# A change to a kernel

A Trainium2 kernel in raw Bass. Each change is traced through the code before it is run; then its result is given, and at the end why.

## The inputs

From the reference program:

~~~python
kernel_name = 'mk_flamingo_gated_d2_seqx_r8_c0b0f7'
~~~

The reference program's inputs, by name, type and shape:

~~~text
x: float32 [64, 64, 256]
ctx_512: float32 [64, 64, 64]
g_xattn: float32 [2]
g_ffn: float32 [2]
L0_ffn_gate_w: float32 [64, 256]
L0_ffn_gu_w: float32 [64, 128, 256]
L0_ffn_dp_w: float32 [64, 256, 64]
L0_ffn_sh_gate_w: float32 [64, 256]
L0_ffn_sh_up_w: float32 [64, 256]
L0_ffn_sh_down_w: float32 [256, 64]
L0_ffn_sh_gate1_w: float32 [1, 256]
L1_xattn_Wc: float32 [256, 256]
L1_xattn_bc: float32 [256]
L1_ffn_w_fc: float32 [1024, 256]
L1_ffn_w_proj: float32 [256, 1024]
~~~

## The kernel

This version passes the check below. Parts that the changes do not touch are left out, as marked.

~~~python
import numpy as np
import concourse.bass as bass
from concourse import mybir
ALU = mybir.AluOpType
ACT = mybir.ActivationFunctionType
AX = mybir.AxisListType
F32 = mybir.dt.float32
F16 = mybir.dt.float16
BF16 = mybir.dt.bfloat16
I32 = mybir.dt.int32
RMAX = bass.bass_isa.ReduceOp.max
P = 128
B, S, H = 64, 64, 256
C = 64
NT = B * S // P
G = 4
E, I = 64, 64
# ... lines 18 to 21 left out
KT = H // P
FF = 1024
NF = FF // P
PW = KT * 2 * P + H
SMW = 4 * 64
EW = 3 * H
SW = KT * P + H
EX1 = E + 1
XW = 2 * H
NHALF = 2
HT = NT // NHALF
HTOK = HT * P
TILES = 192
GT = 4
NG = TILES // GT
NRAW = 3
QT = 4
NQ = NT // QT
NB = NQ // NHALF
NSENT = 2
FRESH = {3: 0, 4: 3}
ALONE = 3
NYA = 4
FIRST_ADD = NG + 4
RS = HTOK + P
XROWS = E * RS + P
YROWS = TILES * P
EPS = 1e-5
FP8_MAX = 448.0
GRID = float(2 ** 20)
FLOOR = 1.5 * 2.0 ** 14
# ... lines 53 to 58 stand in the diff
FD = 4
LAST = NT + 2
LAYERS = ((8, 8), (4, 16))
def const_columns():
    at, out = 0, {}
    for name, width in (("ident", P), ("ones0", 4 * 8), ("ones1", 2 * 4)):
        out[name] = (at, width)
        at += width
    return out, at
def attention_table():
    cols, width = const_columns()
    t = np.zeros((P, width), np.float32)
    r = np.arange(P)[:, None]
    def put(name, block):
        a, w = cols[name]
        t[:, a:a + w] = block.reshape(P, w)
    put("ident", np.eye(P))
    for layer, (nk, d) in enumerate(LAYERS):
        pair = np.arange(nk // 2)[None, :, None]
        head = 2 * pair + (r[:, :, None] >= S)
        put(f"ones{layer}", np.arange(nk)[None, None, :] == head)
# ... lines 80 to 86 stand in the diff
def route_table():
    cols, width = route_columns()
    t = np.zeros((P, width), np.float32)
    r = np.arange(P)[:, None]
    def put(name, block):
        a, w = cols[name]
        t[:, a:a + w] = block
    put("tri", (r < np.arange(P)[None, :]) * 1.0)
    put("ones", np.ones((P, P)))
    put("ident", np.eye(P))
# ... lines 97 to 102 stand in the diff
    at, out = 0, {}
    for name, width in (("tix", TILES), ("t128", TILES), ("thr", HT), ("ebase", 1)):
        out[name] = (at, at + width)
        at += width
    return out, at
def tile_table():
    cols, width = tile_columns()
    t = np.zeros((P, width), np.float32)
    def put(name, block):
        a, z = cols[name]
        t[:, a:z] = block
    put("tix", np.arange(TILES)[None, :])
    put("t128", np.arange(TILES)[None, :] * P + P)
    put("thr", np.arange(HT)[None, :] * P)
    put("ebase", np.minimum(np.arange(P), E - 1)[:, None] * RS + P)
    return t
def mask_table():
    r, out = np.arange(P)[:, None], []
    for nk, d in LAYERS:
        k = np.arange(nk)[None, :]
        own = (r % C) // d == k
        signed = np.where(r < C, r // d == k, -1.0 * (r - C == k))
        out += [np.repeat(m.astype(np.float16), S, axis=1) for m in (own, signed)]
    return np.ascontiguousarray(np.concatenate(out, axis=1)).view(np.float32)
def const_table():
    routes = np.ascontiguousarray(route_table().astype(np.float16)).view(np.float32)
    return np.concatenate([attention_table(), routes, tile_table(), mask_table()], axis=1)
# ... lines 130 to 158 left out
def flamingo_block(nc, x_in, ctx, ctxT, gates, consts, wpairs, wsmall, wshdown, wc_in, bc_in, wfc_in, wproj_in, out):
    sb = lambda name, shape, dt=F32: nc.alloc_sbuf_tensor(name, shape, dt)
    sem = nc.alloc_semaphore
# ... lines 162 to 180 left out
    arena = sb("arena", [P, arena_bytes // 4])
    used = [0]
    def carve(shape, dt=F32):
        n = int(np.prod(shape))
        size = 4 if dt in (F32, I32) else 2
        a = used[0]
        used[0] += -(-n * size // 64) * 16
        assert used[0] <= arena_bytes // 4 - NT * 8, used[0] * 4
        v = arena[:, a:a + -(-n * size // 4)]
        if dt != F32:
            v = v.bitcast(dt)
        if len(shape) == 2:
            v = v.rearrange("p (a b) -> p a b", b=shape[1])
        if len(shape) == 3:
            v = v.rearrange("p (a b c) -> p a b c", b=shape[1], c=shape[2])
        if len(shape) == 4:
            v = v.rearrange("p (a b c d) -> p a b c d", b=shape[1], c=shape[2], d=shape[3])
        return v
    W8 = arena[:, arena_bytes // 4 - NT * 8:].rearrange("p (t k) -> p t k", k=8)
    W0 = C + 8
    KM = carve([2 * 8 * S], F16)
    VD = [carve([2, 4 * W0]) for _ in range(2)]
    lasting = used[0]
    XG = [carve([G, C + W0]) for _ in range(2)]
    after_xg = used[0]
    Q1 = [carve([G, P], F16) for _ in range(2)]
    Q2 = [carve([G, P], F16) for _ in range(2)]
    KD1 = [carve([2, 8 * S], F16) for _ in range(2)]
    KD2 = [carve([2, 8 * S], F16) for _ in range(2)]
    EX = [carve([512]) for _ in range(4)]
    PVS = carve([G, P])
    RC = carve([G, 8])
    ON = [carve([H]) for _ in range(2)]
    ont_at = used[0]
    stage = [(carve([2 * KT, 2, I]), carve([2, H])) for _ in range(2)]
    used[0] = ont_at
    ONT = [carve([KT, P]) for _ in range(2)]
    XD = [carve([H]) for _ in range(2)]
    rcols, RCW = route_columns()
    tcols, TCW = tile_columns()
    used[0] = 0
    TAB = carve([NHALF, 2, TILES], I32)
    late_row = carve([HT, 8], I32)
    gap_at = used[0]
# ... lines 225 to 232 stand in the diff
    mv0, ve0, rs0 = (AM[:, a:a + QT * c].rearrange("p (t c) -> p t c", c=c) for a, c in ((0, 2), (8, 1), (12, 1)))
    own_mr = AM[:, :].rearrange("p (t c) -> p t c", c=2)
    kept = V[:, :, :].rearrange("p b c -> p (b c)")
    kept16 = kept.bitcast(F16)
    in_kept = [kept16[:, QT * XW * n:QT * XW * (n + 1)].rearrange("p (i w) -> p i w", i=QT) for n in range(4)]
    in_stage = arena[:, ont_at:ont_at + QT * XW // 2].bitcast(F16).rearrange("p (i w) -> p i w", i=QT)
    tiles_c = arena[:, ont_at:ont_at + TCW]
    ROW = [in_kept[0], in_kept[1], in_stage, in_kept[0]] + in_kept
    P1 = [arena[:, ont_at + QT * XW // 2:ont_at + QT * XW // 2 + HT * E].rearrange("p (t e) -> p t e", e=E), carve([HT, E])]
    ver_own = carve([HT, 1])
    rows_at = used[0]
    XN = carve([QT, H])
    XT = carve([2 * KT, QT * P], F16)
    LG = carve([QT, E + 1])
    v8, p8 = carve([QT, 8]), carve([QT, 8])
    nv, su, ri = (carve([QT, 1]) for _ in range(3))
    th, sg = ([carve([QT, 1]) for _ in range(2)] for _ in range(2))
    quarter = carve([1])
    MR, EXL = carve([QT, E]), carve([QT, E])
    MK, MS = carve([QT, E], F16), carve([E])
    SUM = [carve([E], F16) for _ in range(2)]
    INN = carve([QT * P])
    SIH, SIL = carve([QT * P], F16), carve([QT * P], F16)
# ... lines 256 to 262 stand in the diff
    RO = carve([NHALF, TILES])
# ... lines 264 to 281 stand in the diff
    R, HS = ([carve([CH]) for _ in range(4)] for _ in range(2))
    CC, UU = ([carve([CH], BF16) for _ in range(4)] for _ in range(2))
    U8 = [carve([NF - FD, CH], BF16) for _ in range(2)]
    assert used[0] <= 4 * 4 * CH
    used[0] = 4 * 4 * CH
    YO = [carve([2 * H]) for _ in range(2)]
# ... lines 288 to 292 left out
    WP = fr[:, 10240:10240 + NF * H]
    wc = fr[:, 22528:23040].rearrange("p (k h) -> p k h", k=KT)
    MINE = [[a[:, 8 * H * n:8 * H * (n + 1)].rearrange("p (k h) -> p k h", k=8) for n in range(2)] for a in (kept, fr[:, 18432:22528])]
# ... lines 296 to 300 left out
    WP8 = hb[:, 10240:10240 + NF * H].rearrange("p (f h) -> p f h", f=NF)
# ... lines 302 to 307 left out
    ident = cv("ident")
    tpb = [bank[n].bitcast(F16)[:, 0:4 * KT * P].rearrange("p (i n t) -> p i n t", i=2, n=2 * KT) for n in range(2)]
    gub = [bank[2 + n] for n in range(2)]
    yb = [[bank[4 + 2 * n + m].rearrange("p (q h) -> p q h", q=2) for m in range(2)] for n in range(2)]
    def tcv(name):
        a, z = tcols[name]
        return tiles_c[:, a:z]
# ... lines 315 to 321 stand in the diff
    sent = [sem(f"sent{i}") for i in range(NSENT)]
    d_fill = sem("d_fill")
    d_ys = [sem(f"d_ys{i}") for i in range(2)]
    d_x, d_kt, d_ctx = ([sem(f"{n}{part}") for part in range(parts)] for n, parts in (("d_x", 3), ("d_kt", 2), ("d_ctx", 2)))
    FIRST = ((0, 8), (8, B))
    PIECES = (FIRST[0],) + tuple((8 + 14 * n, 22 + 14 * n) for n in range(4))
    d_wf = sem("d_wf")
    stored = [sem(f"stored{i}") for i in range(2)]
    kt_hi, kv_ready, tanh_done = sem("kt_hi"), sem("kv_ready"), sem("tanh_done")
    whi_done, wlo_done = sem("whi_done"), sem("wlo_done")
    half_set = sem("half_set")
    side_v = side_s = sem("side")
    lnames = ("stats", "mv", "ve", "rs", "out")
    LNA = {n: sem("ln_" + n) for n in lnames}
    LND = {n: sem("lnd_" + n) for n in lnames}
# ... lines 337 to 340 left out
    A = [{n: sem(f"{n}{layer}") for n in names if layer or n not in later} for layer in range(2)]
# ... lines 342 to 346 left out
    def gu_view(t, at):
        return RW[:, bass.ds(2 * t, 2), at:at + KT * P].rearrange("p e (m i) -> p e m i", i=I)
    def tile_x(t):
        return x[:, bass.ds(t, 1), :].rearrange("p a h -> p (a h)") if not known(t) else x[:, t, :]
    def span(layer, part):
        return (HT * part, HT * (part + 1)) if layer == 0 else (0, NT)
    def attention_shape(layer):
        nk, d = LAYERS[layer]
        return nk, d, nk // 2, C + nk, G * nk * S // 512, nk // 4
    rnames = ("hi", "lo", "tp", "xt", "lg", "top", "ex", "inner", "place", "rk", "small", "split", "gu", "sth", "sih", "sih2", "sdn",
              "xadd", "cn", "table", "est")
# ... lines 358 to 368 stand in the diff
        return len(INNER_STEPS) * b + INNER_STEPS.index(step) + 1
    def place_at(step, b):
        return len(PLACE) * b + PLACE.index(step) + 1
    mnames = ("xd", "gu", "sl", "cb", "in", "ih", "ih2", "il", "dn", "ye", "ya")
    M = {n: sem("m_" + n) for n in mnames}
    NGG = NHALF * NG
# ... lines 375 to 377 left out
    F = {n: sem("f_" + n) for n in fnames}
    with nc.Block() as block:
# ... lines 380 to 383 left out
        def scattered(eng, count):
            for i in range(NSENT):
                eng.wait_ge(sent[i], 16 * 8 // NSENT * count)
        @block.sync
        def _(sp):
            sp.dma_start(cst[:, :], consts[:, 0:CW]).then_inc(d_small, 16)
            sp.dma_start(KM.bitcast(F32), masks(0)).then_inc(d_small, 16)
            sp.dma_start(x[:, 0:4, :], xv[:, 0:4, :]).then_inc(d_x[0], 16)
            for n, g in enumerate(gates):
                sp.dma_start(gate[:, 2 * n:2 * n + 2], g.rearrange("(a d) -> a d", a=1).to_broadcast([P, 2])).then_inc(d_small, 16)
            def keys(part):
                b0, b1 = FIRST[part]
                for half in range(2):
                    sp.dma_start(KF[half * C:(half + 1) * C, b0 * S:b1 * S], ctxT[:, b0 * S:b1 * S]).then_inc(d_kt[part], 16)
            def values(part):
                b0, b1 = FIRST[part]
                for half in range(2):
# ... lines 401 to 413 stand in the diff
            sp.dma_start(x[:, 12:NT, :], xv[:, 12:NT, :]).then_inc(d_x[2], 16)
            sp.wait_ge(half_set, 3)
            def pads(n):
                e0, e1 = E * n // (NPAIR - 2), E * (n + 1) // (NPAIR - 2)
                for h in range(NHALF):
                    pad = xs[h][0:E * RS, :].rearrange("(e r) w -> r e w", r=RS)[0:P]
                    sp.dma_start(pad[:, e0:e1, :], ZERO.unsqueeze(1).to_broadcast([P, e1 - e0, H])).then_inc(d_fill, 16)
# ... lines 421 to 430 stand in the diff
                sp.dma_start(smf.rearrange("p k w -> p (k w)"), wsmall).then_inc(d_route, 16)
            route_constants(0)
            for half in range(2):
                sp.dma_start(shared[half * I:(half + 1) * I, :], wshdown).then_inc(d_route, 16)
            sp.wait_ge(d_route, 16 * 4)
            for n in range(NPAIR - 2):
                pads(n)
            route_constants(1)
# ... lines 439 to 445 stand in the diff
                for half in range(2):
                    sp.dma_start(V[half * S:(half + 1) * S, n * 8:n * 8 + 8, :], ctx[n * 8:n * 8 + 8].rearrange("b t c -> t b c")).then_inc(d_ctx[n > 0], 16)
            def rows(g):
                h, a = g // NG, g % NG * GT
                _, v = nc.values_load_multi_w_load_instructions(TAB[0:1, h, 1, a:a + GT], engines=[sp.engine], min_val=0, max_val=XROWS - P,
                                                                skip_runtime_bounds_check_because="the table's rows all lie inside")
                return v
            def fetch(g):
                v = rows(g)
                if g >= NRAW:
                    sp.wait_ge(R_["tp"], TURNS + 2 * (g - NRAW + 1))
                for q in range(GT):
                    sp.dma_start(RAW[g % NRAW][:, q, :].bitcast(F32), xs[g // NG][bass.ds(v[q], P), :]).then_inc(d_xr[g % 4], 16)
            def store(g):
                sp.wait_ge(M["ye"], g + 1)
                sp.wait_ge(M["ya"], g + 1)
                a = g % NG * GT * P
                sp.dma_start(ys[g // NG][a:a + GT * P, :].rearrange("(p q) h -> p q h", q=GT), YS[g % 2]).then_inc(d_ys[g % 2], 16)
            for g in range(3):
                fetch(g)
            for g in range(NGG + 1):
                if g + 3 == NG:
                    scattered(sp, NT)
# ... lines 469 to 480 left out
            sp.dma_start(KM[:, 0:2 * 4 * S].bitcast(F32), masks(1)).then_inc(d_late, 16)
            sp.dma_start(WF, wfc_in).then_inc(d_wf, 16)
            sp.dma_start(WP, wproj_in).then_inc(d_wf, 16)
            sp.dma_start(wc, wc_in).then_inc(d_late, 16)
            sp.dma_start(bc, bc_in.rearrange("(a d) -> a d", a=1)).then_inc(d_late, 16)
            with sp.Fori(0, NCH) as c:
                for i in range(2):
                    sp.wait_ge(F["y_done"], 2 * c + i + 1)
                    stand_alone(sp, side_s)
                    sp.dma_start(ov[:, bass.ds(c * TPC + 2 * i, 2), :], YO[i].rearrange("p (a h) -> p a h", h=H)).then_inc(stored[i], 16)
# ... lines 491 to 493 left out
        def _(pool):
# ... lines 495 to 504 left out
            def rstd(slots, mean_var, shifted, dst, l, n, count):
                pool.tensor_tensor(shifted[:, slots, :], mean_var[:, slots, 1:2], epsilon[:, :].unsqueeze(1).to_broadcast([P, count, 1]), ALU.add).then_inc(l["ve"], 1)
                pool.wait_ge(l["ve"], n)
                pool.tensor_tensor(dst[:, slots, :], shifted[:, slots, :], neghalf[:, :].unsqueeze(1).to_broadcast([P, count, 1]), ALU.pow).then_inc(l["rs"], count)
            def attention(layer, a):
                nk, d, npair, w, _, _ = attention_shape(layer)
                ones = cv(f"ones{layer}")
                if layer == 0:
                    pool.wait_ge(d_small, 16 * 4)
# ... lines 514 to 520 left out
                for j in range(2):
                    for b in range(2):
                        pool.tensor_copy(VD[j][:, b, 0:npair * w].rearrange("p (n w) -> p n w", w=w)[:, :, C:w],
                                         ones.rearrange("p (n k) -> p n k", k=nk)).then_inc(a["vd_set"], 1)
                def step(t, j):
# ... lines 526 to 537 left out
                    if layer == 0 and inside(t, 0, HT):
                        for n in (2 * t, 2 * t + 1):
                            pool.wait_ge(whi_done, 2 * n + 2)
                            pool.tensor_tensor(gu_view(n, SW), stage[n % 2][0].rearrange("p m e i -> p e m i"), gu_view(n, 0), ALU.subtract).then_inc(wlo_done, 1)
                            pool.wait_ge(wlo_done, 2 * n + 1)
                            stand_alone(pool, side_v)
                            pool.tensor_tensor(RW[I:P, 2 * n:2 * n + 2, KT * P:SW], stage[n % 2][1][I:P],
                                               RW[I:P, 2 * n:2 * n + 2, KT * P:SW], ALU.subtract).then_inc(wlo_done, 1)
                            pool.wait_ge(wlo_done, 2 * n + 2)
# ... lines 547 to 557 left out
            def gather(n):
# ... lines 559 to 563 left out
                pool.indirect_dma_start(MINE[t // HT][t % 2][:, k, :], None, ys[t // HT],
                                        bass.IndirectOffsetOnAxis(ap=idx[:, t, k:k + 1], axis=0)).then_inc(d_ya[n % NYA], 16)
            attention(0, A[0])
            for part in range(NHALF):
# ... lines 568 to 570 left out
                for b in range(1, ALONE):
                    own = slice(QT * b, QT * (b + 1))
                    pool.wait_ge(LNA["mv"], seen + QT * (b + 1))
                    deviations(*(v[:, own, :] for v in (mvr, ver, rsr)), QT)
                for t in range(HT * part, HT * (part + 1)):
                    b, i = t // QT, t % QT
                    if t == HT * part + 2:
                        own = slice(QT * ALONE, HT)
# ... lines 579 to 583 left out
                    pool.wait_ge(R_["place"], place_at("index", b))
                    for n in range(t * 8, t * 8 + 8):
                        if n >= NSENT:
                            pool.wait_ge(sent[n % NSENT], 16 * (n // NSENT))
                        pool.indirect_dma_start(xs[part], bass.IndirectOffsetOnAxis(ap=at_row[part][:, t % HT, n % 8:n % 8 + 1], axis=0), ROW[b][:, i, :].bitcast(F32), None).then_inc(sent[n % NSENT], 16)
# ... lines 589 to 595 left out
            for c in range(1, NCH):
# ... lines 597 to 599 left out
                pool.tensor_tensor(ux, ux, cx, ALU.add).then_inc(F["u_done"], 1)
                pool.wait_ge(F["u_done"], c + 1)
                pool.tensor_tensor(X8[:, :, c * CH:(c + 1) * CH], ux.rearrange("p (k t) -> p k t", k=KT),
                                   cx.rearrange("p (k t) -> p k t", k=KT), ALU.subtract).then_inc(F["x8_ready"], 1)
        @block.scalar
        def _(act):
# ... lines 606 to 611 left out
            act.wait_ge(d_small, 16 * 4)
# ... lines 613 to 618 left out
            def attention(layer, a, part=0):
# ... lines 620 to 622 left out
                def blocks(v, half):
                    at = v[half * S:(half + 1) * S, 0, half * d:(half + 1) * d]
                    return bass.AP(at.tensor, at.offset, [list(at.ap[0]), [4 * W0, 2], [w + 2 * d, npair], [1, d]])
# ... lines 626 to 628 left out
                def exps(t, j, u):
                    n = t * 2 * nsc + u
                    back = 4 // (2 * nsc)
                    if past(t, back):
                        act.wait_ge(a["pv_ready"], t - back + 1)
                    act.wait_ge(a["sc_ready"], n + 1)
# ... lines 635 to 644 stand in the diff
                    if within(t):
                        for u in range(nsc):
                            exps(t, j, u)
                    if layer == 0 and part == 0 and within(t):
                        high_weights(2 * t)
                    if within(t):
# ... lines 651 to 662 left out
                    if layer == 1 and within(t - 1):
                        act.wait_ge(a["ont_ready"], t)
                        act.copy(ONT[1 - j], bank[7][:, 0:H].rearrange("p (k t) -> p k t", k=KT)).then_inc(a["onts_ready"], 1)
# ... lines 666 to 671 left out
                    if within(t + 2):
# ... lines 673 to 678 left out
                        for half in range(2):
                            act.copy(blocks(VD[j], half), V[half * S:(half + 1) * S, bass.ds((t + 2) * 2, 2), :]
                                     .rearrange("p b (n r) -> p b n r", r=2 * d)[:, :, :, half * d:(half + 1) * d]).then_inc(a["vd_ready"], 1)
                    if layer == 0 and known(t) and -1 <= t < 3:
                        high_keys(t + 2)
                    if layer == 1 and within(t - 3):
                        act.wait_ge(F["tp_ready"], t - 2)
                        act.copy(XF[:, :, bass.ds((t - 3) * P, P)], bank[0][:, 0:H].rearrange("p (k t) -> p k t", k=KT)).then_inc(F["xf_ready"], 1)
# ... lines 687 to 693 left out
            def high(b):
                act.wait_ge(LNA["out"], HT * (b // NB + 1) + QT * (b + 1))
                if b in FRESH:
                    scattered(act, QT * (FRESH[b] + 1))
                act.copy(ROW[b][:, :, 0:H], XN).then_inc(R_["hi"], 1)
# ... lines 699 to 706 left out
            def shared_gate(b):
# ... lines 708 to 710 left out
                act.activation(INN[0:I], bank[5][0:I, :], ACT.Tanh, scale=0.5).then_inc(R_["sth"], 1)
            def exps_of(b):
                act.wait_ge(R_["top"], top_at("negated", b))
                if b >= 1:
                    act.wait_ge(R_["place"], place_at("weighted", b - 1))
                for i in range(QT):
                    mm = act.activation(EXL[:, i, :], LG[:, i, 0:E], ACT.Exp, bias=nv[:, i, :])
                mm.then_inc(R_["ex"], 1)
                if b >= 2:
                    act.wait_ge(R_["inner"], inner_at("gain", b - 2))
                act.activation(th[b % 2], LG[:, :, E:E + 1], ACT.Tanh, scale=0.5).then_inc(R_["ex"], 1)
            def shared_high(b):
# ... lines 723 to 725 left out
                act.copy(SIH[0:I], INN[0:I]).then_inc(R_["sih"], 1)
            for part in range(NHALF):
                first, end = NB * part, NB * (part + 1)
# ... lines 729 to 731 left out
                if part == 0:
                    act.wait_ge(d_route, 16 * 4)
                    act.copy(RW[:, E, 0:KT * P].rearrange("p (k w) -> p k w", k=KT), smf[:, :, E:E + 2 * I]).then_inc(R_["split"], 1)
                    act.copy(RW[:, E, KT * P:SW], shared).then_inc(R_["split"], 1)
                turned(first)
                for s in range(first + 1, end + 1):
                    if s < end:
                        high(s)
                    shared_gate(s - 1)
                    exps_of(s - 1)
                    if s < end:
                        turned(s)
# ... lines 744 to 749 stand in the diff
            turned_rows(0)
            for g in range(NGG + 1):
                j = g % 2
                if g + 1 < NGG:
                    turned_rows(g + 1)
                if g < NGG:
                    act.wait_ge(M["gu"], (g + 1) * GT)
                    if g >= 2:
                        act.wait_ge(M["in"], g - 1)
                    act.activation(SL[j], gub[j][0:I, :], ACT.Silu).then_inc(M["sl"], 1)
# ... lines 760 to 762 left out
                    act.copy(IH[j][0:I], IN[j].rearrange("p (q t) -> p q t", q=GT)).then_inc(M["ih"], 1)
# ... lines 764 to 797 left out
        def _(dve):
            def low_keys(n):
                b0, b1 = PIECES[n]
                dve.wait_ge(kt_hi, n + 1)
                dve.tensor_tensor(KL[0:C, b0:b1, :].rearrange("p b t -> p (b t)"), KF[0:C, b0 * S:b1 * S],
                                  KH[0:C, b0:b1, :].rearrange("p b t -> p (b t)"), ALU.subtract).then_inc(kv_ready, 1)
# ... lines 804 to 809 left out
            def norm(j, dst, src, done):
# ... lines 811 to 813 left out
                dve.tensor_scalar(dst[-1], src, mean, dev, ALU.subtract, ALU.mult).then_inc(done, 1)
            def rooted(t):
                return min(t + 4, NT) + min(max(t - 2, 0), NT)
            def everywhere(dst, n, turns, done):
                dve.wait_ge(F["amx"], turns)
                dve.tensor_reduce(dst, bank[7][:, 0:n * P].rearrange("p (n t) -> p n t", n=n), AX.X, ALU.max).then_inc(done, 1)
            def biggest(dst, src, done):
                dve.tensor_reduce(dst, src, AX.X, ALU.max, apply_absolute_value=True).then_inc(done, 1)
# ... lines 822 to 835 left out
            def quantise(src, inv, cc, uu, n, kind):
# ... lines 837 to 839 left out
                dve.scalar_tensor_tensor(uu, src, inv, cc, ALU.mult, ALU.add).then_inc(F[kind + "u_done"], 1)
            def weight_rounding(n):
                part = slice((n % 2) * 2 * CH, (n % 2 + 1) * 2 * CH)
                src = (WF, WP)[n // 2][:, part]
                dst = (WF8, WP8)[n // 2].rearrange("p k f -> p (k f)")[:, part]
                quantise(src, FS[:, 12 + n // 2:13 + n // 2], CW8[n % 2], UW8[n % 2], n, "w")
                dve.wait_ge(F["wu_done"], n + 1)
                dve.tensor_tensor(dst, UW8[n % 2], CW8[n % 2], ALU.subtract).then_inc(F["w8_ready"], 1)
            def attention(layer, a, part=0):
# ... lines 849 to 853 left out
                if layer == 0 and part == 1:
                    dve.wait_ge(R_["sdn"], NB)
                    dve.wait_ge(R_["sih"], NB)
# ... lines 857 to 860 left out
                else:
                    dve.wait_ge(d_late, 16 * 3)
                def diagonal(t, dst, keys, n, done):
                    m = KM[:, n * nk * S:(n + 1) * nk * S].rearrange("p (k t) -> p k t", k=nk)
                    dve.tensor_tensor(dst[:, :, 0:nk * S].rearrange("p b (k t) -> p b k t", k=nk),
                                      keys[:, bass.ds(t * 2, 2), :].unsqueeze(2).to_broadcast([P, 2, nk, S]),
                                      m.unsqueeze(1).to_broadcast([P, 2, nk, S]), ALU.mult).then_inc(done, 1)
                def heads(ap):
                    return ap.rearrange("p (k g d) -> p g k d", g=G, d=d)
                def maxima(t, j, u):
                    n = t * nmx + u + 1
                    dve.wait_ge(a["mx_ready"], n)
                    dve.tensor_reduce(XG[j][:, u * gpu:(u + 1) * gpu, 2 * C:C + w],
                                      bank[2 + u % 2][:, :].rearrange("p (g k t) -> p g k t", g=gpu, t=S),
                                      AX.X, ALU.max).then_inc(a["mx_done"], 1)
# ... lines 876 to 878 left out
                def step(t, j):
# ... lines 880 to 927 left out
                    if within(t - 1) and layer == 0:
                        dve.wait_ge(a["on_ready"], t)
                        dve.scalar_tensor_tensor(tile_x(t - 1), ON[1 - j], tg[:, 0:1], tile_x(t - 1), ALU.mult, ALU.add).then_inc(a["x_done"], 1)
                    if within(t + 2):
                        dve.wait_ge(a["q_hi"], t + 3)
                        dve.tensor_tensor(Q1[j][C:P], bank[0][C:P, :].rearrange("p (g s) -> p g s", g=G),
                                          Q1[j][C:P], ALU.subtract).then_inc(a["q_ready"], 1)
# ... lines 935 to 948 left out
                    if within(t - 1) and layer == 1:
                        dve.wait_ge(a["y_ready"], t)
                        dve.scalar_tensor_tensor(tile_x(t - 1), bank[1][:, 0:H], tg[:, 1:2], tile_x(t - 1), ALU.mult, ALU.add).then_inc(a["x_done"], 1)
# ... lines 952 to 976 left out
            def add(n, end):
                if 0 <= n < end:
# ... lines 979 to 982 left out
                    dve.scalar_tensor_tensor(tile_x(t), MINE[t // HT][t % 2][:, k, :], W8[:, t, k:k + 1], tile_x(t), ALU.mult, ALU.add).then_inc(M["cb"], 1)
# ... lines 984 to 986 left out
            def normalise(b):
                if b >= 1:
                    dve.wait_ge(R_["lo"], b)
                part, own = b // NB, b % NB > 0
                dve.wait_ge(LNA["rs"], HT * (2 * part + 1) + QT * (b % NB + 1))
# ... lines 992 to 995 left out
            def low(b):
                dve.wait_ge(R_["hi"], b + 1)
                dve.tensor_tensor(ROW[b][:, :, H:2 * H], XN, ROW[b][:, :, 0:H], ALU.subtract).then_inc(R_["lo"], 1)
            def shared_inner(b):
                dve.wait_ge(R_["sth"], b + 1)
                dve.scalar_tensor_tensor(INN[0:I], INN[0:I], 1.0, bank[5][0:I, :], ALU.add, ALU.mult).then_inc(R_["inner"], 1)
                dve.wait_ge(R_["inner"], inner_at("gate", b))
                dve.tensor_tensor(INN[0:I], bank[5][I:P, :], INN[0:I], ALU.mult).then_inc(R_["inner"], 1)
            def shared_low(b):
# ... lines 1005 to 1007 left out
                dve.tensor_copy(SIH[I:P], SIH[0:I]).then_inc(R_["sih2"], 1)
                dve.tensor_tensor(SIL[0:I], INN[0:I], SIH[0:I], ALU.subtract).then_inc(R_["inner"], 1)
            def shared_gain(b):
                dve.wait_ge(R_["ex"], 2 * b + 2)
                dve.tensor_scalar(sg[b % 2], th[b % 2], 1.0, quarter, ALU.add, ALU.mult).then_inc(R_["inner"], 1)
# ... lines 1013 to 1021 left out
            def top(b):
                dve.wait_ge(R_["lg"], b + 1)
                if b >= 1:
                    dve.wait_ge(R_["ex"], 2 * b)
                dve.tensor_copy(LG, bank[2 + b % 2][:, 0:QT * (E + 1)].rearrange("p (i e) -> p i e", i=QT)).then_inc(R_["top"], 1)
# ... lines 1027 to 1032 left out
                for i in range(QT):
                    mm = dve.match_replace(MR[:, i, :], v8[:, i, :], LG[:, i, 0:E], -3.0e38)
# ... lines 1035 to 1038 left out
                dve.tensor_tensor(MK, MR, LG[:, :, 0:E], ALU.not_equal).then_inc(R_["top"], 1)
                dve.wait_ge(R_["top"], top_at("mask", b))
                dve.tensor_reduce(MS, MK.rearrange("p i e -> p e i"), AX.X, ALU.add).then_inc(R_["top"], 1)
                dve.wait_ge(R_["top"], top_at("spread", b))
                dve.tensor_tensor(SUM[1 - b % 2], before(b), MS, ALU.add).then_inc(R_["top"], 1)
            def places(b):
# ... lines 1045 to 1048 left out
                part, t0 = b // NB, QT * (b % NB)
                own = P1[part][:, t0:t0 + QT, :]
                dve.scalar_tensor_tensor(own, bank[4][:, 0:QT * E].rearrange("p (i e) -> p i e", i=QT), 1.0, MK, ALU.add, ALU.mult).then_inc(R_["place"], 1)
                dve.wait_ge(R_["place"], place_at("position", b))
                for i in range(QT):
                    mm = dve.max(p8[:, i, :], P1[part][:, t0 + i, :])
                mm.then_inc(R_["place"], 1)
                dve.wait_ge(R_["place"], place_at("first8", b))
                dve.tensor_scalar(at_row[part][:, t0:t0 + QT, :], p8, -1.0, None, ALU.add).then_inc(R_["place"], 1)
            def weights(b):
                dve.wait_ge(R_["ex"], 2 * b + 1)
# ... lines 1060 to 1080 stand in the diff
                attention(0, A[0], part)
                dve.wait_ge(A[0]["x_done"], HT * (part + 1))
                normalise(first)
                dve.wait_ge(d_route, 16 * (4 + 2 * part))
                row_stat(HT * part + QT)
                row_stat(HT * part + QT + 1)
                low(first)
                dve.tensor_copy(small_h[:, :, 0:E], smf[:, :, 0:E]).then_inc(R_["small"], 1)
                dve.tensor_copy(small_h[:, :, E:E + 1], smf[:, :, E + 2 * I:E + 2 * I + 1]).then_inc(R_["small"], 1)
                dve.wait_ge(R_["small"], 5 * part + 2)
                dve.tensor_tensor(small_l[:, :, 0:E], smf[:, :, 0:E], small_h[:, :, 0:E], ALU.subtract).then_inc(R_["small"], 1)
                dve.tensor_tensor(small_l[:, :, E:E + 1], smf[:, :, E + 2 * I:E + 2 * I + 1], small_h[:, :, E:E + 1], ALU.subtract).then_inc(R_["small"], 1)
                dve.tensor_scalar(quarter, tg[:, 2:3], 0.25, None, ALU.mult).then_inc(R_["small"], 1)
                if part == 0:
                    dve.wait_ge(R_["split"], 2)
                    dve.tensor_tensor(RW[:, E, SW:EW].rearrange("p (k w) -> p k w", k=KT), smf[:, :, E:E + 2 * I],
                                      RW[:, E, 0:KT * P].rearrange("p (k w) -> p k w", k=KT), ALU.subtract).then_inc(R_["split"], 1)
                    dve.tensor_tensor(RW[I:P, E, KT * P:SW], shared[I:P], RW[I:P, E, KT * P:SW], ALU.subtract).then_inc(R_["split"], 1)
                dve.memset(SIL[I:P], 0.0)
# ... lines 1100 to 1128 left out
            dve.wait_ge(d_route, 16 * 7)
            dve.tensor_tensor(cnt[0:E], cnt[0:E], tcv("ebase")[0:E].to_broadcast([E, NHALF]), ALU.subtract).then_inc(R_["cn"], 1)
# ... lines 1131 to 1134 left out
            dve.tensor_reduce(ntw[0:E], GTC[0:E], AX.X, ALU.add).then_inc(R_["table"], 1)
            dve.wait_ge(R_["table"], NHALF + 1)
            dve.tensor_copy(ntf[0:E], ntw[0:E]).then_inc(R_["table"], 1)
            dve.tensor_scalar(ntf128[0:E], ntw[0:E], float(P), None, ALU.mult).then_inc(R_["table"], 1)
            dve.scalar_tensor_tensor(padf[0:E], ntw[0:E], float(P), cnt[0:E], ALU.mult, ALU.subtract).then_inc(R_["table"], 1)
            dve.wait_ge(R_["est"], 1)
            dve.tensor_copy(endc[0:E], bank[4][0:E, 0:NHALF]).then_inc(R_["table"], 1)
            dve.tensor_tensor(OFF, bank[5][:, 0:NHALF * E].rearrange("p (h e) -> p h e", h=NHALF), rcv("base").unsqueeze(1).to_broadcast([P, NHALF, E]),
                              ALU.subtract).then_inc(R_["table"], 1)
            dve.wait_ge(R_["table"], NHALF + 5)
            dve.tensor_tensor(offc[0:E], endc[0:E], ntw[0:E], ALU.subtract).then_inc(R_["table"], 1)
# ... lines 1146 to 1151 left out
            dve.tensor_tensor(OH[0:E], AB[0:E], AT[0:E], ALU.subtract).then_inc(R_["table"], 1)
            dve.wait_ge(R_["est"], 3)
            for h in range(NHALF):
                dve.scalar_tensor_tensor(RO[0:1, h, :], bank[7][0:1, h * TILES:(h + 1) * TILES], -1.0, tcv("t128")[0:1], ALU.mult, ALU.add).then_inc(R_["table"], 1)
            est = bank[6][0:1, 0:NHALF * TILES].rearrange("p (h n) -> p h n", h=NHALF)
            dve.tensor_scalar(TAB[0:1, :, 0, :], est, float(E - 1), None, ALU.min).then_inc(R_["table"], 1)
            dve.wait_ge(R_["table"], 4 * NHALF + 9)
            dve.scalar_tensor_tensor(RO[0:1], est, float(RS), RO[0:1], ALU.mult, ALU.add).then_inc(R_["table"], 1)
            dve.wait_ge(R_["table"], 4 * NHALF + 10)
            dve.tensor_scalar(TAB[0:1, :, 1, :], RO[0:1], float(E * RS), None, ALU.min).then_inc(R_["table"], 1)
            for h in range(NHALF):
                own = P1[h]
                dve.scalar_tensor_tensor(own, OFF[:, h:h + 1, :].to_broadcast([P, HT, E]), float(P), own, ALU.mult, ALU.add).then_inc(R_["table"], 1)
            dve.wait_ge(R_["table"], 5 * NHALF + 11)
            for t in range(NT):
                dve.max(P8[:, t, :], P1[t // HT][:, t % HT, :]).then_inc(R_["table"], 1)
            dve.wait_ge(R_["table"], MAXED)
            dve.tensor_scalar(TILE_OF, P8, 1.0 / P, -0.5 - 0.5 / P, ALU.mult, ALU.add).then_inc(R_["table"], 1)
            dve.tensor_scalar(GROUP_OF, P8, 0.25 / P, -0.5 - 0.125 / P, ALU.mult, ALU.add).then_inc(R_["table"], 1)
            dve.wait_ge(R_["table"], MAXED + 1)
            dve.tensor_scalar(TILE_OF, TILE_OF, WHOLE, None, ALU.add).then_inc(R_["table"], 1)
            dve.wait_ge(R_["table"], MAXED + 2)
            dve.tensor_scalar(GROUP_OF, GROUP_OF, WHOLE, None, ALU.add).then_inc(R_["table"], 1)
            dve.wait_ge(R_["table"], MAXED + 3)
            dve.tensor_scalar(TILE_OF, TILE_OF, WHOLE, None, ALU.subtract).then_inc(R_["table"], 1)
            dve.wait_ge(R_["table"], MAXED + 4)
            dve.tensor_scalar(GROUP_OF, GROUP_OF, WHOLE, None, ALU.subtract).then_inc(R_["table"], 1)
            dve.wait_ge(R_["table"], MAXED + 5)
            dve.scalar_tensor_tensor(TILE_OF, TILE_OF, (1.0 - P * GT) / GT, P8, ALU.mult, ALU.add).then_inc(R_["table"], 1)
            dve.wait_ge(R_["table"], MAXED + 7)
            dve.scalar_tensor_tensor(GROUP_OF, GROUP_OF, P - 1.0, TILE_OF, ALU.mult, ALU.add).then_inc(R_["table"], 1)
            dve.wait_ge(R_["table"], MAXED + 8)
            dve.wait_ge(d_fill, FILLS)
            dve.tensor_scalar(idx[:, :, :], GROUP_OF, float(GT), -float(GT), ALU.mult, ALU.add).then_inc(R_["table"], 1)
            dve.wait_ge(R_["table"], TABLE_DONE)
            for j in range(2):
                dve.memset(IL[j][I:P], 0.0)
            def turned_rows(g):
                dve.wait_ge(R_["tp"], TURNS + 2 * g + 2)
                if g >= 2:
                    dve.wait_ge(M["gu"], (g - 1) * GT)
                dve.tensor_copy(XTP[g % 2][:, :, 2 * P:4 * P].rearrange("p n (i t) -> p n i t", i=2), tpb[1].rearrange("p i n t -> p n i t")).then_inc(M["xd"], 1)
            turned_rows(0)
            for g in range(NGG + 1):
# ... lines 1196 to 1199 left out
                if g < NGG:
# ... lines 1201 to 1204 left out
                    dve.tensor_tensor(IN[j], gub[j][I:P, :], SL[j], ALU.mult).then_inc(M["in"], 1)
# ... lines 1206 to 1213 left out
                if g < NGG:
# ... lines 1215 to 1217 left out
                    dve.tensor_copy(IH[j][I:P], IH[j][0:I]).then_inc(M["ih2"], 1)
# ... lines 1219 to 1289 left out
        def _(pe):
            def attention(layer, a, part=0):
# ... lines 1292 to 1406 left out
                if layer == 1:
                    pe.wait_ge(d_late, 16 * 3)
# ... lines 1409 to 1424 left out
            def ranks(b):
                pe.wait_ge(R_["top"], top_at("sum", b))
                if b >= 1:
                    pe.wait_ge(R_["place"], place_at("position", b - 1))
# ... lines 1429 to 1444 left out
            def logits(b):
                pe.wait_ge(R_["xt"], 2 * b + 2)
                if b % NB == 0:
                    pe.wait_ge(R_["small"], 5 * (b // NB + 1))
# ... lines 1449 to 1473 left out
            for part in range(NHALF):
# ... lines 1475 to 1477 left out
                pe.wait_ge(d_route, 16 * (4 + 2 * part))
# ... lines 1479 to 1488 left out
            pe.wait_ge(R_["place"], place_at("position", NQ - 1))
            pe.matmul(bank[4][0:E, 0:NHALF], rcv("upto")[0:E, :], ntf[0:E], start=True, stop=True)
            for h in range(NHALF):
                o = bank[5][:, h * E:(h + 1) * E]
                pe.matmul(o, ntf[0:E, h:h + 1].to_broadcast([E, P]), rcv("below")[0:E, :], start=True, stop=False)
                mm = pe.matmul(o, padf[0:E, h:h + 1].to_broadcast([E, P]), rcv("part")[0:E, :], start=False, stop=True)
            mm.then_inc(R_["est"], 1)
            pe.wait_ge(R_["table"], 3 * NHALF + 8)
            pe.wait_ge(R_["xadd"], NQ)
            pe.matmul(bank[6][0:1, 0:NHALF * TILES], rcv("ones")[0:E, 0:1], AT[0:E].rearrange("p h n -> p (h n)"), start=True, stop=True).then_inc(R_["est"], 1)
            for h in range(NHALF):
                o = bank[7][0:1, h * TILES:(h + 1) * TILES]
# ... lines 1501 to 1507 stand in the diff
                                                                skip_runtime_bounds_check_because="the table holds 0 to E - 1 alone")
                return v
            def turn_rows(g, q):
                m, i = q // 2, q % 2
                if q == 0:
                    pe.wait_ge(d_xr[g % 4], 16 * GT * (g // 4 + 1))
# ... lines 1514 to 1517 left out
                for n in range(2 * KT):
                    mm = pe.transpose(tpb[m][:, i, n, :], RAW[g % NRAW][:, q, n * P:(n + 1) * P], rcv("ident"))
                if i == 1:
                    mm.then_inc(R_["tp"], 1)
            def gate_up(g, q, v):
# ... lines 1523 to 1529 left out
                wx = RW[:, bass.ds(v[q], 1), :].rearrange("p a w -> p (a w)")
                split(gub[j][:, q * P:(q + 1) * P], lambda a, w, k: wx[:, w * SW + k * P:w * SW + (k + 1) * P],
                      lambda a, w, k: XTP[j][:, a * KT + k, q * P:(q + 1) * P]).then_inc(M["gu"], 1)
# ... lines 1533 to 1561 left out
            def spread(src):
                pe.transpose(bank[7][:, 0:P], src.to_broadcast([P, P]), ident).then_inc(F["amx"], 1)
# ... lines 1564 to 1657 left out
~~~

## The check

Each version is built for the chip and then run in the instruction-level simulator with its race detector on. The run must end, and the outputs must be finite and agree with the reference within bounds. A version can fail by a data race, a semaphore race, a deadlock, NaN or inf, wrong values, a read of memory that it has not written, or a refusal by the build. The simulator fills memory that was never written with NaN and refuses most reads of bytes that still belong to an earlier tile.

## Change 1, to the kernel above

~~~diff
--- before.py
+++ after.py
@@ -53,6 +53,7 @@
 SHORT_GRID = 17.0
 SHORT_FLOOR = 1.5 * 2.0 ** -2
 WHOLE = 1.5 * 2.0 ** 23
+FINE = 2.0 ** 16
 ROOT_MAX = FP8_MAX ** 0.5
 FGRP = 4
 NX = 4
@@ -80,7 +81,7 @@
     return t
 def route_columns():
     at, out = 0, {}
-    for name, width in (("tri", P), ("ones", P), ("ident", P), ("base", E), ("upto", E), ("below", E), ("part", E)):
+    for name, width in (("tri", P), ("ones", P), ("ident", P), ("base", E), ("upto", E), ("below", E), ("part", E), ("twice", E)):
         out[name] = (at, width)
         at += width
     return out, at
@@ -97,6 +98,7 @@
     put("base", np.broadcast_to(np.arange(E)[None, :] * (RS // P) + 1, (P, E)))
     put("below", (r < np.arange(E)[None, :]) * (r < E))
     put("upto", (r <= np.arange(E)[None, :]) * (r < E))
+    put("twice", np.broadcast_to(2.0 * np.arange(E)[None, :] + 2.0, (P, E)))
     put("part", (r == np.arange(E)[None, :]) / P)
     return t
 def tile_columns():
@@ -225,8 +227,10 @@
     used[0] = lasting
     RCST = carve([RCW], F16)
     after_table = used[0]
-    smf, shared = carve([KT, SMW]), carve([H])
+    smf = carve([KT, SMW])
+    k8, l8, e8 = (carve([QT, 8]) for _ in range(3))
     assert used[0] <= after_xg
+    shared = W8.rearrange("p t k -> p (t k)")
     used[0] = after_xg
     at_row = [arena[:, arena_bytes // 4 - HT * 8:].bitcast(I32).rearrange("p (t k) -> p t k", k=8), late_row]
     mvr, ver, rsr = carve([HT, 2]), carve([HT, 1]), carve([HT, 1])
@@ -256,7 +260,8 @@
     small_h, small_l = carve([KT, E + 1], F16), carve([KT, E + 1], F16)
     cnt = FS[:, 0:NHALF]
     ntw, endc, offc = (carve([NHALF]) for _ in range(3))
-    T8 = carve([8, E])
+    EM, REST = carve([QT, E]), carve([QT, E])
+    KEY = LG[:, :, 0:E]
     assert used[0] <= ont_at, (used[0] - ont_at) * 4
     used[0] = rows_at
     AT, AB, OH = (carve([NHALF, TILES], F16) for _ in range(3))
@@ -264,18 +269,23 @@
     GTC, ntf, ntf128, padf = carve([NHALF, HT]), carve([NHALF], F16), carve([NHALF], F16), carve([NHALF], F16)
     P8, TILE_OF, GROUP_OF = (carve([NT, 8]) for _ in range(3))
     OFF = carve([NHALF, E])
+    overlay_end = used[0]
     assert used[0] <= rows_at + 2048
     ZERO = idx[:, :, :].rearrange("p t k -> p (t k)").bitcast(F32)
     used[0] = gap_at
     IH, spare = [carve([GT, P], F16) for _ in range(2)], carve([GT, P], F16)
     assert used[0] <= lasting
+    used[0] = overlay_end
+    RAW = [carve([GT, XW], F16) for _ in range(NRAW)]
+    XTP = [carve([2 * KT, GT * P], F16)]
+    assert used[0] <= ont_at + QT * XW // 2
+    XTP.append(carve([2 * KT, GT * P], F16))
     used[0] = after_table
-    RAW = [carve([GT, XW], F16) for _ in range(NRAW)]
-    XTP = [carve([2 * KT, GT * P], F16) for _ in range(2)]
     INNER = [carve([GT * P]) for _ in range(2)]
     IN, SL = [v[0:I] for v in INNER], [v[I:P] for v in INNER]
     IL = [spare, carve([GT, P], F16)]
     YS = [carve([GT, H]) for _ in range(2)]
+    assert used[0] <= overlay_end
     xs = [nc.dram_tensor(f"xs{h}", (XROWS, XW // 2), F32, kind="Internal").ap() for h in range(NHALF)]
     ys = [nc.dram_tensor(f"ys{h}", (YROWS, H), F32, kind="Internal").ap() for h in range(NHALF)]
     used[0] = 0
@@ -315,7 +325,7 @@
     def rcv(name):
         a, w = rcols[name]
         return RCST[:, a:a + w]
-    d_small, d_late, d_w, d_route = (sem(n) for n in ("d_small", "d_late", "d_w", "d_route"))
+    d_small, d_late, d_route = (sem(n) for n in ("d_small", "d_late", "d_route"))
     d_stage = [sem(f"d_stage{n}") for n in range(2)]
     d_xr = [sem(f"d_xr{i}") for i in range(4)]
     d_ya = [sem(f"d_ya{i}") for i in range(NYA)]
@@ -358,11 +368,12 @@
     R_ = {n: sem("r_" + n) for n in rnames}
     MAXED = 5 * NHALF + 11 + NT
     TABLE_DONE = MAXED + 9
+    TAB_DONE = 4 * NHALF + 11
     TOP = ("copy", "top", "negated", "replaced", "mask", "spread", "sum")
     TURNS = 2 * NQ
     INNER_STEPS = ("gate", "product", "low", "gain")
-    PLACE = ("position", "first8", "index", "weighted", "total", "inverse", "same0", "own0", "sum0", "same1", "own1", "sum1",
-             "same2", "own2", "sum2", "same3", "own3", "sum3", "weight")
+    PLACE = ("position", "first8", "index", "weighted", "total", "masked", "inverse", "key", "back", "key8", "rest", "fine", "fine8",
+             "half", "whole", "twice", "own8", "rest8", "sum8", "weight")
     def top_at(step, b):
         return len(TOP) * b + TOP.index(step) + 1
     def inner_at(step, b):
@@ -401,13 +412,16 @@
                     sp.dma_start(V[half * S:(half + 1) * S, b0:b1, :], ctx[b0:b1].rearrange("b t c -> t b c")).then_inc(d_ctx[part], 16)
             keys(0)
             values(0)
-            def pair(n, dst, done):
-                sp.dma_start(dst[0].rearrange("p m e i -> p (m e i)"), wpairs[:, bass.ds(n, 1), 0:KT * 2 * P].rearrange("p a w -> p (a w)")).then_inc(done, 16)
-                for e in range(2):
-                    for half in range(2):
-                        sp.dma_start(dst[1][half * I:(half + 1) * I, e, :], wpairs[e * I:(e + 1) * I, bass.ds(n, 1), KT * 2 * P:PW].rearrange("p a w -> p (a w)")).then_inc(done, 16)
+            def pair(n):
+                if n >= 2:
+                    sp.wait_ge(wlo_done, 2 * (n - 2) + 1)
+                sp.dma_start(stage[n % 2][0].rearrange("p m e i -> p (m e i)"), wpairs[:, n, 0:KT * 2 * P]).then_inc(d_stage[n % 2], 16)
+                if n >= 2:
+                    sp.wait_ge(wlo_done, 2 * (n - 1))
+                for half in range(2):
+                    sp.dma_start(stage[n % 2][1][half * I:(half + 1) * I], wpairs[:, n, KT * 2 * P:PW].rearrange("(e p) w -> p e w", p=I)).then_inc(d_stage[n % 2], 16)
             for n in range(2):
-                pair(n, stage[n], d_stage[n])
+                pair(n)
             keys(1)
             sp.dma_start(x[:, 4:12, :], xv[:, 4:12, :]).then_inc(d_x[1], 16)
             values(1)
@@ -421,10 +435,7 @@
                     if n == 0:
                         sp.dma_start(xs[h][E * RS:E * RS + P, :], ZERO).then_inc(d_fill, 16)
             for n in range(2, NPAIR):
-                sp.wait_ge(wlo_done, 2 * (n - 1))
-                if n > 2:
-                    sp.wait_ge(d_w, 80 * (n - 2))
-                pair(n, stage[n % 2], d_w)
+                pair(n)
             def route_constants(part):
                 sp.wait_ge(A[0]["t2_ready"], HT * (part + 1))
                 sp.dma_start(RCST.bitcast(F32), consts[:, CW:CW + RCW // 2]).then_inc(d_route, 16)
@@ -439,7 +450,7 @@
             sp.wait_ge(d_route, 16 * 6)
             scattered(sp, QT * 3)
             sp.dma_start(tiles_c, consts[:, CW + RCW // 2:CW + RCW // 2 + TCW]).then_inc(d_route, 16)
-            sp.wait_ge(R_["table"], TABLE_DONE)
+            sp.wait_ge(R_["table"], TAB_DONE)
             sp.wait_ge(d_fill, FILLS)
             scattered(sp, HT)
             def again(n):
@@ -635,10 +646,7 @@
                     act.activation(EX[(u + (0 if nsc == 2 else 2 * j)) % 4], bank[4 + u % 2][:, :], ACT.Exp,
                                    scale=d ** -0.5).then_inc(a["ex_ready"], 1)
                 def high_weights(n):
-                    if n < 2:
-                        act.wait_ge(d_stage[n], 80)
-                    else:
-                        act.wait_ge(d_w, 80 * (n - 1))
+                    act.wait_ge(d_stage[n % 2], 48 * (n // 2 + 1))
                     act.copy(gu_view(n, 0), stage[n % 2][0].rearrange("p m e i -> p e m i")).then_inc(whi_done, 1)
                     act.copy(RW[:, 2 * n:2 * n + 2, KT * P:SW], stage[n % 2][1]).then_inc(whi_done, 1)
                 def step(t, j):
@@ -744,6 +752,8 @@
                     shared_high(s - 1)
             def turned_rows(g):
                 act.wait_ge(R_["tp"], TURNS + 2 * g + 1)
+                if g == 1:
+                    act.wait_ge(R_["table"], TABLE_DONE)
                 if g >= 2:
                     act.wait_ge(M["gu"], (g - 2) * GT + 2)
                 act.copy(XTP[g % 2][:, :, 0:2 * P].rearrange("p n (i t) -> p n i t", i=2), tpb[0].rearrange("p i n t -> p n i t")).then_inc(R_["xt"], 1)
@@ -1060,21 +1070,39 @@
                 dve.tensor_tensor(MR, EXL, MK, ALU.mult).then_inc(R_["place"], 1)
                 dve.wait_ge(R_["place"], place_at("weighted", b))
                 dve.tensor_reduce(su, MR, AX.X, ALU.add).then_inc(R_["place"], 1)
+                dve.tensor_tensor(EM, MK, rcv("twice").unsqueeze(1).to_broadcast([P, QT, E]), ALU.mult).then_inc(R_["place"], 1)
                 dve.wait_ge(R_["place"], place_at("total", b))
                 dve.reciprocal(ri, su).then_inc(R_["place"], 1)
+                dve.wait_ge(R_["ex"], 2 * b + 2)
+                dve.wait_ge(R_["place"], place_at("masked", b))
+                dve.tensor_tensor(KEY, EM, MR, ALU.add).then_inc(R_["place"], 1)
+                dve.wait_ge(R_["place"], place_at("key", b))
+                dve.tensor_tensor(REST, KEY, EM, ALU.subtract).then_inc(R_["place"], 1)
                 for i in range(QT):
-                    t = QT * b + i
-                    dve.wait_ge(R_["place"], place_at("same%d" % i, b) - 1)
-                    if t == HT:
-                        scattered(dve, HT)
-                    dve.tensor_tensor(T8, P1[t // HT][:, t % HT, :].unsqueeze(1).to_broadcast([P, 8, E]), p8[:, i, :].unsqueeze(2).to_broadcast([P, 8, E]),
-                                      ALU.is_equal).then_inc(R_["place"], 1)
-                    dve.wait_ge(R_["place"], place_at("same%d" % i, b))
-                    dve.tensor_tensor(T8, T8, MR[:, i, :].unsqueeze(1).to_broadcast([P, 8, E]), ALU.mult).then_inc(R_["place"], 1)
-                    dve.wait_ge(R_["place"], place_at("own%d" % i, b))
-                    dve.tensor_reduce(W8[:, t, :], T8, AX.X, ALU.add).then_inc(R_["place"], 1)
-                dve.wait_ge(R_["place"], place_at("sum3", b))
+                    mm = dve.max(k8[:, i, :], KEY[:, i, :])
+                mm.then_inc(R_["place"], 1)
+                dve.wait_ge(R_["place"], place_at("back", b))
+                dve.tensor_tensor(REST, MR, REST, ALU.subtract).then_inc(R_["place"], 1)
+                dve.wait_ge(R_["place"], place_at("rest", b))
+                dve.scalar_tensor_tensor(REST, REST, FINE, EM, ALU.mult, ALU.add).then_inc(R_["place"], 1)
+                dve.wait_ge(R_["place"], place_at("fine", b))
+                for i in range(QT):
+                    mm = dve.max(l8[:, i, :], REST[:, i, :])
+                mm.then_inc(R_["place"], 1)
+                dve.tensor_scalar(e8, k8, 0.5, -0.25, ALU.mult, ALU.add).then_inc(R_["place"], 1)
+                dve.wait_ge(R_["place"], place_at("half", b))
+                dve.tensor_scalar(e8, e8, WHOLE, None, ALU.add).then_inc(R_["place"], 1)
+                dve.wait_ge(R_["place"], place_at("whole", b))
+                dve.tensor_scalar(e8, e8, WHOLE, 2.0, ALU.subtract, ALU.mult).then_inc(R_["place"], 1)
+                dve.wait_ge(R_["place"], place_at("twice", b))
+                dve.tensor_tensor(k8, k8, e8, ALU.subtract).then_inc(R_["place"], 1)
+                dve.tensor_tensor(l8, l8, e8, ALU.subtract).then_inc(R_["place"], 1)
+                if b == NB:
+                    scattered(dve, HT)
                 own = W8[:, QT * b:QT * (b + 1), :]
+                dve.wait_ge(R_["place"], place_at("rest8", b))
+                dve.scalar_tensor_tensor(own, l8, 1.0 / FINE, k8, ALU.mult, ALU.add).then_inc(R_["place"], 1)
+                dve.wait_ge(R_["place"], place_at("sum8", b))
                 dve.scalar_tensor_tensor(own, own, tg[:, 2:3], ri.to_broadcast([P, QT, 8]), ALU.mult, ALU.mult).then_inc(R_["place"], 1)
             for part in range(NHALF):
                 first, end = NB * part, NB * (part + 1)
@@ -1501,7 +1529,7 @@
                 pe.matmul(o, ntf128[0:E, h:h + 1], AT[0:E, h, :], start=True, stop=False)
                 mm = pe.matmul(o, padf[0:E, h:h + 1], OH[0:E, h, :], start=False, stop=True)
             mm.then_inc(R_["est"], 1)
-            pe.wait_ge(R_["table"], TABLE_DONE)
+            pe.wait_ge(R_["table"], TAB_DONE)
             def experts(g):
                 h, a = g // NG, g % NG * GT
                 _, v = nc.values_load_multi_w_load_instructions(TAB[0:1, h, 0, a:a + GT], engines=[pe.engine], min_val=0, max_val=E - 1,
~~~

### Trace

1. Hunks in order.
 - FINE = 2^16 is added.
 - route_columns gains "twice" (64 fp16 columns), and route_table fills it with 2e+2.
 - `shared` moves onto W8. k8, l8 and e8 take its old place.
 - T8 is replaced by EM and REST, and KEY names LG[:, :, 0:E].
 - RAW and XTP move behind overlay_end; INNER, IL and YS move down.
 - d_w is dropped, and TAB_DONE = 19 and new PLACE names appear.
 - pair(n) issues 3 DMAs on d_stage[n%2], and high_weights waits for 48 per use.
 - SP and PE wait for TAB_DONE instead of TABLE_DONE; ACT waits for TABLE_DONE at g == 1.
 - weights(b) is rewritten.

2. Constants. RCW = 3*128+5*64 = 704 fp16 = 352 floats, an even number of 64-byte units. The DMA slices of consts past CW, the one loaded into tiles_c among them, use RCW, and 2..128 is exact in fp16. The DVE read of "twice" comes after `dve.wait_ge(d_route, 16 * (4 + 2 * part))`. Two constant loads plus two shared loads make 4 in part 0; two more make 6.

3. Arena in floats. KM 512 and VD 1152 give lasting = 1664. XG 1088 gives after_xg = 2752. Q1, Q2, KD1, KD2, EX, PVS, RC and ON lead to ont_at = 8928. after_table is 1664+352 = 2016; smf 512 and three 32s end at 2624, below 2752.
 Route buffers: mvr, ver and rsr end at 2816; P1[1] is 2816..3840; ver_own makes rows_at 3856. XN 1024, XT 1024, LG 272, then the small ones: MR/EXL end at 6880, INN at 7648, SIH/SIL at 8160, small_h/l at 8320, ntw/endc/offc at 8368. EM and REST, 256 each, end at 8880, below 8928.

4. Overlay. AT, AB, OH 576, RO 384, GTC 32, three 16s, P8/TILE_OF/GROUP_OF 768 and OFF 128 sum to 1936. So overlay_end = 5792, inside the 2048 assert. RAW is 5792..8864 and XTP[0] 8864..9888, below 9952. XTP[1] is 9888..10912, under the 10976 that stage already reached. INNER, IL[1] and YS run 2016..5344, below 5792. All the asserts hold.

5. Stage loads. Each use is one DMA plus two, 3*16 = 48. For n = 2, `sp.wait_ge(wlo_done, 1)` means the pool finished reading stage[0][0] of pair 0. That subtraction is taken to follow both ACT copies, since `pool.wait_ge(whi_done, 2 * n + 2)` precedes it. The second wait, 2, frees stage[0][1]. For n = 31 the waits are 59 and 60, the two subtractions of pair 29. Could two uses mix on one semaphore? ACT's wait for 48 precedes whi_done, hence wlo_done, hence the next increments, so every wait needs all increments issued so far. The view "(e p) w -> p e w" gives [64, 2, 256], the same rows as the old four transfers.

6. `shared` on W8: NT*8 = 256 = H. Its upper half is also at_row[0]. The last reads are ACT's copy (split 2, awaited by DVE) and DVE's `shared[I:P]` subtraction, both ahead of DVE's first writes by places(0) and weights(0). Later, W8[16:] over at_row[0] is guarded by `if b == NB: scattered(dve, HT)`, the same tile 16 as before.

7. TAB_DONE. After 4*2+9 = 17 comes the RO update (18), then the TAB row write (19); P1 updates give 21 = 5*2+11. So 19 is exactly the second TAB write, all by DVE, a strict FIFO as the Trainium skill's PSUM page states. What does DVE still touch after 19? OFF, P1[0] (9952..10976), P1[1], P8, TILE_OF, GROUP_OF, idx: none in 5792..9888. ntw and offc lie in RAW but are last read before 19; tcv reads also end before it. ACT and PE uses of LG, INN, SIH and SIL precede `pe.wait_ge(R_["xadd"], NQ)`, which feeds est and then TAB. PSUM reads of banks 5, 6 and 7 by DVE also precede 19.

8. XTP[1] over P1[0]: ACT's first write there is turned_rows(1), which now waits for TABLE_DONE; DVE's own half follows TABLE_DONE in its stream. SL over P1[1]: ACT waits `M["gu"] >= GT`, which needs q = 2, 3 from DVE's turned_rows(0), after TABLE_DONE. IL memsets are DVE's, after it too. YS needs the down projection, later still. No cycle arises: DVE reaches TABLE_DONE on est and d_fill alone, both produced earlier.

9. PLACE order. Code increments: weighted, total, masked, inverse, key, back, key8, rest, fine, fine8, half, whole, twice, own8, rest8, sum8, weight. The tuple matches. Each read-after-write has a wait: e8 from k8 is covered by the "fine" wait, l8-e8 by "twice", the final sum by "rest8", ri by "sum8".

10. KEY over LG. ACT reads LG for EXL and th; `dve.wait_ge(R_["ex"], 2 * b + 2)` covers both. Could top(b+1) run before weights(b)? The loop is left out, but both share single MR and MK buffers, which already forced top after the old weights. Could the new wait deadlock? th(b) needs gain(b-2); by the inner count that precedes gate(b-1). ACT's shared_high(b-1), issued before exps_of(b), needs shared_inner(b-1)'s result by its evident dataflow (its waits are left out), and shared_gain(b) waits on the same count.

11. Numbers. MR lies in [0, 1], so KEY lies in [2e+2, 2e+3], descending by expert as p8 is, since "base" grows with e. e = 63: ulp at 128 is 2^-16, residual at most 2^-17, times 2^16 at most 0.5, so fine lies in 2e+1.5..2e+2.5 and keeps the order; unselected entries are 0. e8 = e+0.75..e+1.25 rounds to e+1 through WHOLE, then doubles to 2e+2. k8-e8 plus l8/FINE restores the weight to about fp32. Later OFF keeps expert order in P8, so W8 and idx agree.

12. k8 and "twice" lie in XG's range, which part 1 attention rewrites. maxima is DVE's own write, after weights(3); any other XG writer is in omitted lines. YS now lies under Q1..KD2 of layer 1; the second-half gathers need every ys store, but the layer 1 prologue is omitted. Neither shows a fault.

13. Operands. The new DVE ops read SBUF only, with immediates or broadcasts; fp16 times fp16 goes to fp32 and max takes 64 elements. All are ordinary forms.

14. Weighing. The riskiest new access is XTP[1] on P1[0], closed by ACT's TABLE_DONE wait at g == 1; next is RAW after TAB_DONE, closed by the address sum. No printed line gives a failure. The forecast is a pass, with residual risk of a race in the omitted layer 1 start.

Verdict before the run: it passes the check (chance of passing: 80 in 100).

### Result

The version passed the check.

## Why change 1 passed

A near version failed with a data race:

~~~text
RaceCondition: Single-core race (core 0)
WRITE(arena) without proper synchronization with prior op READ(arena) which is DVE instruction #1004, but this WRITE is only synchronized with DVE instructions through #1001.
Prior Instruction I-10895 : DVE Max wait:S[r_table]>=21 out=[dt.float32@arena_set+4896:[[11232, 128], [1, 8]]] in=[dt.float32@arena_set+9952:[[11232, 128], [1, 64]]]  update:S[r_table]++1
Current Instruction I-7433 : ACT TensorCopy wait:S[r_tp]>=19 out=[dt.float16@arena_set+19776:[[22464, 128], [512, 4], [1, 256]]] in=[dt.float16@bank_set:[[8192, 128], [128, 4], [512, 2], [1, 128]]]  update:S[r_xt]++1
~~~

From that version to this one:

~~~diff
--- before.py
+++ after.py
@@ -753,4 +753,6 @@
             def turned_rows(g):
                 act.wait_ge(R_["tp"], TURNS + 2 * g + 1)
+                if g == 1:
+                    act.wait_ge(R_["table"], TABLE_DONE)
                 if g >= 2:
                     act.wait_ge(M["gu"], (g - 2) * GT + 2)
~~~

The risky place is the new position of the second XTP buffer. `XTP.append(carve([2 * KT, GT * P], F16))` starts at float 9888 of the arena and ends at 10912; P1[0] starts at 9952 and ends at 10976.

The change also lets SP and PE start once r_table reaches TAB_DONE = 4*2+11 = 19. P1[0] is still in use then: DVE updates it and takes `dve.max(P8[:, t, :], P1[t // HT][:, t % HT, :])` afterwards. ACT's `turned_rows(1)` makes ACT's first write to XTP[1] (DVE's half comes after its own wait for TABLE_DONE), and the added `act.wait_ge(R_["table"], TABLE_DONE)` (62) under `if g == 1:` holds it until those reads are over. XTP[0], 8864 to 9888, does not meet P1[0].

The near version lacks only that wait, and its message fits. ACT writes fp16 offset 19776, which is float 9888, waiting only for r_tp >= 19, that is TURNS 16 + 2*1 + 1. The DVE Max reads float 9952 for 64 elements with r_table >= 21. The write is ordered only through DVE #1001, likely the TAB row write that brings r_table to 19; the Max is #1004.

The rule comes from the message: a write needs an order with the earlier read of the same bytes. The wait for r_tp >= 19 gives none for reads that follow TAB_DONE.

The trace in hindsight. The forecast was right. Step 8 decided it: it paired XTP[1] with P1[0] and closed the pair with the wait at g == 1, the very line the near version lacks. Steps 3, 4 and 7 supply addresses and counts that recount correctly.

Step 8 has one false claim: "DVE reaches TABLE_DONE on est and d_fill alone". Printed code also has `dve.wait_ge(d_route, 16 * 7)` before the table work. SP issues that load before its own TAB_DONE wait, so no cycle follows.

Step 12 also has a wrong extent: Q1 ends at float 3264 and YS runs 3296 to 5344, so YS lies under Q2..KD2, and it is INNER and IL[1] that meet Q1. The verdict does not turn on it.

Steps 7, 10 and 12 rested partly on left-out lines: shared_high's waits, some ACT and PE readers, the layer 1 start. The pass leaves no reported fault there in this simulator run; chip behaviour is not run.

To carry over. When a buffer is moved onto another's bytes and its producers are released at an earlier semaphore count, list what still reads the old bytes after that count, and find for each first writer a wait that covers the last such read.
